# A change to a kernel

A Trainium2 kernel in raw Bass. Each change is traced through the code before it is run; then its result is given, and at the end why.

## The inputs

From the reference program:

~~~python
kernel_name = 'mk_rec_standalone_d1_rec_r8_9c35a6'
_drawn_inputs = setup_inputs
def setup_inputs(seed: int=0):
    np.random.seed(seed)
    _w = jnp.asarray
    def _rec_inputs():
        import jax
        import jax.numpy as jnp
        _rk = jax.random.key(seed)
        r_goods = -6.35064e-05 + 0.99983 * jax.random.normal(jax.random.fold_in(_rk, 1), (2048, 200, 32), jnp.float32)
        r_candidate_ad = -0.00499425 + 1.0058 * jax.random.normal(jax.random.fold_in(_rk, 2), (2048, 32), jnp.float32)
        return (r_goods, r_candidate_ad)
    r_goods, r_candidate_ad = _rec_inputs()
    def _L0_rec_setup():
        import jax, jax.numpy as jnp
        import numpy as np
        B, N, K = (1024, 200, 32)
        HID = 36
        IN_DIM = K * (K + 2)
        key = jax.random.key(seed)
        ks = jax.random.split(key, 4)
        candidate_ad = jax.random.normal(ks[0], (B, K), dtype=jnp.float32)
        goods = jax.random.normal(ks[1], (B, N, K), dtype=jnp.float32)
        W1 = jax.random.normal(ks[2], (IN_DIM, HID), dtype=jnp.float32) * (1.0 / np.sqrt(IN_DIM))
        b1 = jnp.zeros((HID,), dtype=jnp.float32)
        W2 = jax.random.normal(ks[3], (HID, 1), dtype=jnp.float32) * (1.0 / np.sqrt(HID))
        b2 = jnp.zeros((1,), dtype=jnp.float32)
        return {'candidate_ad': candidate_ad, 'goods': goods, 'W1': W1, 'b1': b1, 'W2': W2, 'b2': b2}
    _L0_rec_all = _L0_rec_setup()
    _L0_rec_in = {k: v for k, v in _L0_rec_all.items() if k in ('W1', 'b1', 'W2', 'b2')}
    del _L0_rec_all
    return {'r_goods': r_goods, 'r_candidate_ad': r_candidate_ad, 'L0_rec_W1': _L0_rec_in['W1'], 'L0_rec_b1': _L0_rec_in['b1'], 'L0_rec_W2': _L0_rec_in['W2'], 'L0_rec_b2': _L0_rec_in['b2']}
def setup_inputs(seed=0):
    import zlib
    import numpy as np
    out = dict(_drawn_inputs(seed))
    spreads = {'L0_rec_b1': (0.0, 0.352)}
    factors = {}
    for name, (base, spread) in spreads.items():
        noise = np.random.default_rng([zlib.crc32(name.encode()), seed]).standard_normal(out[name].shape)
        drawn = base * np.exp(spread * noise) if base else spread * noise
        out[name] = jnp.asarray(drawn.astype(out[name].dtype))
    for name, factor in factors.items():
        out[name] = (out[name] * factor).astype(out[name].dtype)
    return out
~~~

## The kernel

This version passes the check below.

~~~python
from contextlib import ExitStack
import concourse.bass as bass
from concourse import mybir
F32 = mybir.dt.float32
BF16 = mybir.dt.bfloat16
ALU = mybir.AluOpType
ACT = mybir.ActivationFunctionType
P = 128
B, N, K, H = 2048, 200, 32, 36
HM = 32
HX = H - HM
UNITS = B // 4
PAIR_U = 8
PAIRS = UNITS // PAIR_U
G_SLOTS = 8
A_SLOTS = 3
LAG = 3
T_MAIN = HM // 4
BANK = 512
STORE = 16
C_W1G = 0
C_W1C = C_W1G + H
C_W1X = C_W1C + HM
C_B1M = C_W1X + 64
C_B1X = C_B1M + 1
C_W2M = C_B1X + 1
C_W2X = C_W2M + 64
C_B2 = C_W2X + 128
C_M1 = C_B2 + 1
C_M2 = C_M1 + 1
C_ALL = C_M2 + 1
def build(nc, goods_t, cand_r, cand_u, w1_outer, small, pick, out_t):
    with ExitStack() as ctx:
        def sb(name, shape, dt=F32):
            return ctx.enter_context(nc.sbuf_tensor(name, shape, dt))
        def ps(name, shape):
            return ctx.enter_context(nc.psum_tensor(name, shape, F32))
        def sem(name):
            return ctx.enter_context(nc.semaphore(name))
        goods = sb("goods", [P, G_SLOTS, PAIR_U, N])
        wm = sb("wm", [P, UNITS, HM])
        wx = sb("wx", [P, UNITS // 2, 3, 16])
        act = sb("act", [P, A_SLOTS, 4, 2 * N])
        actx = sb("actx", [P, A_SLOTS, N])
        consts = sb("consts", [P, C_ALL])
        pick_sb = sb("pick_sb", [P, PAIR_U, P], BF16)
        bias = sb("bias", [P, 4, PAIRS, 2])
        biasx = sb("biasx", [P, PAIRS])
        whole = sb("whole", [P, 2, N])
        rest = sb("rest", [P, N])
        top = sb("top", [P, N], BF16)
        mid = sb("mid", [P, N], BF16)
        stack = sb("stack", [P, 2, N], BF16)
        out_stage = sb("out_stage", [P, UNITS])
        early = act[:, :, :, :].rearrange("p a r n -> p (a r n)")
        cand = early[:, 0:4 * UNITS].rearrange("p (r u) -> p r u", r=4)
        candu = early[:, 4 * UNITS:5 * UNITS]
        w1 = early[:, 5 * UNITS:5 * UNITS + (T_MAIN + 1) * K].rearrange("p (t j) -> p t j", j=K)
        w1g = consts[:, C_W1G:C_W1C]
        w1c = consts[:, C_W1C:C_W1X]
        w1x = consts[:, C_W1X:C_B1M].rearrange("p (s m) -> p s m", s=2)
        b1m = consts[:, C_B1M:C_B1X]
        b1x = consts[:, C_B1X:C_W2M]
        w2m = consts[:, C_W2M:C_W2X].rearrange("p (s m) -> p s m", s=2)
        w2x = consts[:, C_W2X:C_B2].rearrange("p (r m) -> p r m", r=4)
        b2 = consts[:, C_B2:C_M1]
        m1 = consts[:, C_M1:C_M2]
        m2 = consts[:, C_M2:C_ALL]
        z_ps = ps("z_ps", [P, 4, BANK])
        x_ps = ps("x_ps", [P, BANK])
        w_ps = ps("w_ps", [P, BANK])
        s_ps = [ps(f"s_ps{i}", [P, BANK]) for i in range(2)]
        def wb_bank(t, x):
            return z_ps[:, x, :] if t % 2 == 0 else (x_ps, w_ps, s_ps[0], s_ps[1])[x][:, :]
        def wx_block(r, x):
            out = wx[32 * r:32 * r + 32, :, 0::2, HX * r + x]
            return out.rearrange("j (p c) s -> j p s c", c=4)
        def wb_units(x):
            return wb_bank(T_MAIN, x).rearrange("j (p s c) -> j p s c", s=2, c=4)
        consts_loaded = sem("consts_loaded")
        cand_loaded = sem("cand_loaded")
        candu_loaded = sem("candu_loaded")
        w1_loaded = sem("w1_loaded")
        pick_loaded = sem("pick_loaded")
        goods_loaded = [sem(f"goods_loaded{i}") for i in range(G_SLOTS)]
        out_stored = sem("out_stored")
        wx_zeroed = sem("wx_zeroed")
        wb_made = sem("wb_made")
        wb_kept = [sem("wb_kept_act"), sem("wb_kept_dve")]
        bias_made = sem("bias_made")
        bias_kept = sem("bias_kept")
        z_done = sem("z_done")
        x_done = sem("x_done")
        act_done = sem("act_done")
        actx_done = sem("actx_done")
        w_done = sem("w_done")
        w_kept = sem("w_kept")
        part_step = sem("part_step")
        s_done = sem("s_done")
        pooled = sem("pooled")
        block = ctx.enter_context(nc.Block())
        def kept_main(t, x):
            return 2 * t + x // 2 + 1
        KEPT_ALL = 2 * T_MAIN + 8
        @block.sync
        def _(sp):
            sp.dma_start(cand[:, :, :], cand_r[:, :, :]).then_inc(cand_loaded, 16)
            sp.dma_start(candu[:, :], cand_u[:, :]).then_inc(candu_loaded, 16)
            for p in range(PAIRS):
                if p >= G_SLOTS:
                    sp.wait_ge(pooled, 4 * (p - G_SLOTS + 1))
                sp.dma_start(goods[:, p % G_SLOTS, :, :].rearrange("p u n -> p (u n)"),
                             goods_t[:, PAIR_U * N * p:PAIR_U * N * (p + 1)]
                             ).then_inc(goods_loaded[p % G_SLOTS], 16)
                q = p - G_SLOTS
                if q >= 0 and q % STORE == STORE - 1:
                    first = PAIR_U * (q + 1 - STORE)
                    sp.dma_start(out_t[:, first:first + PAIR_U * STORE],
                                 out_stage[:, first:first + PAIR_U * STORE]).then_inc(out_stored, 16)
            sp.wait_ge(pooled, 4 * PAIRS)
            first = PAIR_U * (PAIRS - STORE)
            sp.dma_start(out_t[:, first:], out_stage[:, first:]).then_inc(out_stored, 16)
            sp.wait_ge(out_stored, 16 * (PAIRS // STORE))
        @block.gpsimd
        def _(pool):
            nc.gpsimd.memset(wx[:, :, :, :], 0.0).then_inc(wx_zeroed, 1)
            pool.wait_ge(consts_loaded, 16)
            for q in range(PAIRS):
                pool.wait_ge(w_kept, q + 1)
                nc.gpsimd.tensor_scalar(top[:, :], whole[:, q % 2, :], m1, None, ALU.mult).then_inc(part_step, 1)
                pool.wait_ge(part_step, 4 * q + 1)
                nc.gpsimd.tensor_tensor(rest[:, :], whole[:, q % 2, :], top[:, :], ALU.subtract).then_inc(part_step, 1)
                pool.wait_ge(part_step, 4 * q + 2)
                nc.gpsimd.tensor_scalar(mid[:, :], rest[:, :], m2, None, ALU.mult).then_inc(part_step, 1)
                pool.wait_ge(part_step, 4 * q + 3)
                if q >= 2:
                    pool.wait_ge(s_done, 4 * (q - 1))
                nc.gpsimd.tensor_tensor(stack[:, q % 2, :], rest[:, :], mid[:, :], ALU.subtract).then_inc(part_step, 1)
        @block.tensor
        def _(pe):
            pe.wait_ge(w1_loaded, 16)
            pe.wait_ge(cand_loaded, 16)
            for t in range(T_MAIN + 1):
                for x in range(4):
                    if t >= 2:
                        pe.wait_ge(wb_kept[x % 2], kept_main(t - 2, x))
                    for c in range(4):
                        last = nc.tensor.matmul(wb_bank(t, x)[32 * c:32 * c + 32, :], w1[32 * x:32 * x + 32, t, :],
                                                cand[32 * x:32 * x + 32, c, :], start=True, stop=True)
                    last.then_inc(wb_made, 1)
            pe.wait_ge(consts_loaded, 16)
            pe.wait_ge(wb_kept[0], kept_main(T_MAIN - 1, 0))
            for c in range(4):
                src = cand[0:K, :, :].rearrange("i r (p s c) -> i c r p s", s=2, c=4)
                last = nc.tensor.matmul(x_ps[32 * c:32 * c + 32, :], w1c[0:K, :], src[:, c],
                                        start=True, stop=True)
            last.then_inc(bias_made, 1)
            pe.wait_ge(candu_loaded, 16)
            pe.wait_ge(wb_kept[1], kept_main(T_MAIN - 1, 1))
            for s in range(2):
                for c in range(4):
                    src = candu[:, :].rearrange("i (p s c) -> i s c p", s=2, c=4)
                    last = nc.tensor.matmul(w_ps[32 * c:32 * c + 32, 0:PAIRS], w1x[:, s, :], src[:, s, c],
                                            start=s == 0, stop=s == 1)
            last.then_inc(bias_made, 1)
            pe.wait_ge(wb_kept[0], KEPT_ALL)
            pe.wait_ge(wb_kept[1], KEPT_ALL)
            pe.wait_ge(pick_loaded, 16)
            def products(p):
                pe.wait_ge(goods_loaded[p % G_SLOTS], 16 * (p // G_SLOTS + 1))
                for s in range(2):
                    for r in range(4):
                        if s == 0 and p >= 1:
                            pe.wait_ge(act_done, 4 * (p - 1) + r + 1)
                        for c in range(4):
                            last = nc.tensor.matmul(z_ps[32 * c:32 * c + 32, r, N * s:N * s + N],
                                                    wm[32 * r:32 * r + 32, PAIR_U * p + 4 * s + c, :],
                                                    goods[32 * r:32 * r + 32, p % G_SLOTS, 4 * s + c, :],
                                                    start=True, stop=True)
                        if s == 1:
                            last.then_inc(z_done, 1)
            def products_x(p, s):
                if s == 0:
                    if p == 0:
                        pe.wait_ge(bias_kept, 1)
                    else:
                        pe.wait_ge(actx_done, p)
                for c in range(4):
                    left = wx[:, 4 * p + c, s:s + 2, :].rearrange("p b m -> p (b m)")
                    last = nc.tensor.matmul(x_ps[32 * c:32 * c + 32, 0:N], left,
                                            goods[:, p % G_SLOTS, 4 * s + c, :], start=s == 0, stop=s == 1)
                if s == 1:
                    last.then_inc(x_done, 1)
            def row_sums(p, step):
                if step == 0:
                    if p == 0:
                        pe.wait_ge(bias_kept, 2)
                    else:
                        pe.wait_ge(w_kept, p)
                    pe.wait_ge(act_done, 4 * p + 4)
                if step == 2:
                    pe.wait_ge(actx_done, p + 1)
                for r in range(4):
                    if step < 2:
                        left, right = w2m[:, step, :], act[:, p % A_SLOTS, r, N * step:N * step + N]
                    else:
                        left, right = w2x[:, r, :], actx[:, p % A_SLOTS, :]
                    last = nc.tensor.matmul(w_ps[32 * r:32 * r + 32, 0:N], left, right,
                                            start=step == 0, stop=step == 2)
                if step == 2:
                    last.then_inc(w_done, 1)
            def spread(q, f):
                if f == 0:
                    pe.wait_ge(part_step, 4 * q + 4)
                if 4 * q + f >= 2:
                    pe.wait_ge(pooled, 4 * q + f - 1)
                for i in range(2):
                    v = 2 * f + i
                    last = nc.tensor.matmul(s_ps[f % 2][:, N * i:N * i + N], pick_sb[:, v, :], stack[:, q % 2, :],
                                            start=True, stop=True)
                last.then_inc(s_done, 1)
            for p in range(PAIRS + LAG):
                q = p - LAG
                if p < PAIRS:
                    products(p)
                if q >= 0:
                    spread(q, 0)
                    spread(q, 1)
                if 1 <= p <= PAIRS:
                    for step in range(3):
                        row_sums(p - 1, step)
                if p < PAIRS:
                    products_x(p, 0)
                    products_x(p, 1)
                if q >= 0:
                    spread(q, 2)
                    spread(q, 3)
        @block.scalar
        def _(sc):
            sc.dma_start(w1[:, :, :], w1_outer[:, :, :]).then_inc(w1_loaded, 16)
            sc.dma_start(consts[:, :], small[:, :]).then_inc(consts_loaded, 16)
            sc.dma_start(pick_sb[:, :, :], pick[:, :, :]).then_inc(pick_loaded, 16)
            sc.wait_ge(consts_loaded, 16)
            for t in range(T_MAIN):
                for x in (0, 2):
                    sc.wait_ge(wb_made, 4 * t + x + 1)
                    h = 4 * t + x
                    nc.scalar.activation(wm[:, :, h], wb_bank(t, x), ACT.Identity,
                                         bias=w1g[:, h:h + 1]).then_inc(wb_kept[0], 1)
            sc.wait_ge(wx_zeroed, 1)
            for x in (0, 2):
                sc.wait_ge(wb_made, 4 * T_MAIN + x + 1)
                for r in range(4):
                    rows = slice(32 * r, 32 * r + 32)
                    nc.scalar.activation(wx_block(r, x), wb_units(x)[rows], ACT.Identity,
                                         bias=w1g[rows, HM + x:HM + x + 1]).then_inc(wb_kept[0], 1)
            sc.wait_ge(bias_kept, 2)
            for p in range(PAIRS):
                if p >= A_SLOTS:
                    sc.wait_ge(w_done, p - A_SLOTS + 1)
                for r in range(4):
                    sc.wait_ge(z_done, 4 * p + r + 1)
                    for s in range(2):
                        last = nc.scalar.activation(act[:, p % A_SLOTS, r, N * s:N * s + N],
                                                    z_ps[:, r, N * s:N * s + N], ACT.Sigmoid,
                                                    bias=bias[:, r, p, s:s + 1])
                    last.then_inc(act_done, 1)
                sc.wait_ge(x_done, p + 1)
                nc.scalar.activation(actx[:, p % A_SLOTS, :], x_ps[:, 0:N], ACT.Sigmoid,
                                     bias=biasx[:, p:p + 1]).then_inc(actx_done, 1)
        @block.vector
        def _(dve):
            dve.wait_ge(consts_loaded, 16)
            for t in range(T_MAIN):
                for x in (1, 3):
                    dve.wait_ge(wb_made, 4 * t + x + 1)
                    h = 4 * t + x
                    nc.vector.tensor_scalar(wm[:, :, h], wb_bank(t, x), w1g[:, h:h + 1], None,
                                            ALU.add).then_inc(wb_kept[1], 1)
            dve.wait_ge(wx_zeroed, 1)
            for x in (1, 3):
                dve.wait_ge(wb_made, 4 * T_MAIN + x + 1)
                for r in range(4):
                    rows = slice(32 * r, 32 * r + 32)
                    nc.vector.tensor_scalar(wx_block(r, x), wb_units(x)[rows],
                                            w1g[rows, HM + x:HM + x + 1], None, ALU.add).then_inc(wb_kept[1], 1)
            dve.wait_ge(bias_made, 1)
            nc.vector.tensor_scalar(bias[:, :, :, :].rearrange("p r q s -> p (r q s)"), x_ps[:, :], b1m, None,
                                    ALU.add).then_inc(bias_kept, 1)
            dve.wait_ge(bias_made, 2)
            nc.vector.tensor_scalar(biasx[:, :], w_ps[:, 0:PAIRS], b1x, None, ALU.add).then_inc(bias_kept, 1)
            def keep(p):
                dve.wait_ge(w_done, p + 1)
                if p >= 2:
                    dve.wait_ge(part_step, 4 * (p - 2) + 2)
                nc.vector.tensor_scalar(whole[:, p % 2, :], w_ps[:, 0:N], b2, None, ALU.add).then_inc(w_kept, 1)
            def pool_units(q, f):
                dve.wait_ge(s_done, 4 * q + f + 1)
                for i in range(2):
                    v = 2 * f + i
                    u = PAIR_U * q + v
                    last = nc.vector.tensor_tensor_reduce(
                        goods[:, q % G_SLOTS, v, :], s_ps[f % 2][:, N * i:N * i + N], goods[:, q % G_SLOTS, v, :],
                        1.0, 0.0, ALU.mult, ALU.add, out_stage[:, u:u + 1])
                last.then_inc(pooled, 1)
            for p in range(PAIRS + LAG):
                q = p - LAG
                if q >= 0:
                    pool_units(q, 0)
                    pool_units(q, 1)
                if 1 <= p <= PAIRS:
                    keep(p - 1)
                if q >= 0:
                    pool_units(q, 2)
                    pool_units(q, 3)
def kernel(r_goods, r_candidate_ad, L0_rec_W1, L0_rec_b1, L0_rec_W2, L0_rec_b2):
    import numpy as np
    import concourse.bacc as bacc
    from concourse.bass_utils import run_bass_kernel_spmd
    f32 = np.float32
    w1 = np.asarray(L0_rec_W1)
    b1 = np.asarray(L0_rec_b1)
    w2 = np.asarray(L0_rec_W2)[:, 0]
    w1_cand, w1_goods, w1_out = w1[:K], w1[K:2 * K], w1[2 * K:].reshape(K, K, H)
    goods = np.asarray(r_goods).reshape(UNITS, 4, N, K)
    goods_t = np.ascontiguousarray(goods.transpose(1, 3, 0, 2)).reshape(P, UNITS * N)
    by_unit = np.asarray(r_candidate_ad).reshape(UNITS, 4, K).transpose(1, 2, 0)
    cand_u = np.ascontiguousarray(by_unit).reshape(P, UNITS)
    cand_r = np.ascontiguousarray(np.tile(by_unit.transpose(1, 0, 2), (4, 1, 1)))
    w1_outer = np.ascontiguousarray(
        w1_out.reshape(K, K, T_MAIN + 1, 4).transpose(3, 0, 2, 1)).reshape(P, T_MAIN + 1, K)
    small = np.zeros((P, C_ALL), f32)
    small[:, C_W1G:C_W1C] = np.tile(w1_goods, (4, 1))
    small[:, C_W1C:C_W1X] = np.tile(w1_cand[:, :HM], (4, 1))
    w1x = np.zeros((4, K, 2, 2, 4, HX), f32)
    w2m = np.zeros((4, HM, 2, 32), f32)
    w2x = np.zeros((4, 2, 4, HX, 4, 32), f32)
    masks = np.zeros((4, 32, 2), f32)
    pick = np.zeros((4, 32, PAIR_U, 4, 32), mybir.dt.np(BF16))
    for r in range(4):
        for s in range(2):
            w1x[r, :, s, s, r, :] = w1_cand[:, HM:]
            for c in range(4):
                v = 4 * s + c
                w2m[c, :, s, 3 * v:3 * v + 3] = w2[:HM, None]
                w2x[c, s, r, :, r, 3 * v:3 * v + 3] = w2[HM:, None]
                pick[r, 3 * v:3 * v + 3, v, r, :] = 1.0
                masks[r, 3 * v + 1:3 * v + 3, 0] = 1.0
                masks[r, 3 * v + 2, 1] = 1.0
    small[:, C_W1X:C_B1M] = w1x.reshape(P, 64)
    small[:, C_B1M] = np.tile(b1[:HM], 4)
    small[:, C_B1X] = np.tile(b1[HM:], 32)
    small[:, C_W2M:C_W2X] = w2m.reshape(P, 64)
    small[:, C_W2X:C_B2] = w2x.reshape(P, 128)
    small[:, C_B2] = np.asarray(L0_rec_b2)[0]
    small[:, C_M1:C_ALL] = masks.reshape(P, 2)
    nc = bacc.Bacc("TRN2", target_bir_lowering=False, num_devices=1)
    arrays, args = {}, []
    for name, a in (("goods_t", goods_t), ("cand_r", cand_r), ("cand_u", cand_u), ("w1_outer", w1_outer),
                    ("small", small), ("pick", pick.reshape(P, PAIR_U, P))):
        arrays[name] = a
        args.append(nc.dram_tensor(name, a.shape, mybir.dt.from_np(a.dtype), kind="ExternalInput").ap())
    out_t = nc.dram_tensor("out_t", (P, UNITS), F32, kind="ExternalOutput").ap()
    build(nc, *args, out_t)
    r = run_bass_kernel_spmd(nc, [arrays], core_ids=[0])
    got = np.asarray(r.results[0]["out_t"]).reshape(4, K, UNITS).transpose(2, 0, 1)
    return np.ascontiguousarray(got.reshape(B, K))
~~~

## The check

Each version is built for the chip and then run in the instruction-level simulator with its race detector on. The run must end, and the outputs must be finite and agree with the reference within bounds. A version can fail by a data race, a semaphore race, a deadlock, NaN or inf, wrong values, a read of memory that it has not written, or a refusal by the build. The simulator fills memory that was never written with NaN and refuses most reads of bytes that still belong to an earlier tile.

## Change 1, to the kernel above

~~~diff
--- before.py
+++ after.py
@@ -12,12 +12,14 @@
 UNITS = B // 4
 PAIR_U = 8
 PAIRS = UNITS // PAIR_U
-G_SLOTS = 8
+G_SLOTS = 7
 A_SLOTS = 3
 LAG = 3
 T_MAIN = HM // 4
 BANK = 512
 STORE = 16
+WX_CHUNK = 8
+WX_AHEAD = 2
 C_W1G = 0
 C_W1C = C_W1G + H
 C_W1X = C_W1C + HM
@@ -39,6 +41,8 @@
             return ctx.enter_context(nc.semaphore(name))
         goods = sb("goods", [P, G_SLOTS, PAIR_U, N])
         wm = sb("wm", [P, UNITS, HM])
+        wxd = sb("wxd", [P, UNITS // 2, 2, HX])
+        warm = sb("warm", [P, 1])
         wx = sb("wx", [P, UNITS // 2, 3, 16])
         act = sb("act", [P, A_SLOTS, 4, 2 * N])
         actx = sb("actx", [P, A_SLOTS, N])
@@ -70,13 +74,15 @@
         x_ps = ps("x_ps", [P, BANK])
         w_ps = ps("w_ps", [P, BANK])
         s_ps = [ps(f"s_ps{i}", [P, BANK]) for i in range(2)]
-        def wb_bank(t, x):
-            return z_ps[:, x, :] if t % 2 == 0 else (x_ps, w_ps, s_ps[0], s_ps[1])[x][:, :]
-        def wx_block(r, x):
-            out = wx[32 * r:32 * r + 32, :, 0::2, HX * r + x]
-            return out.rearrange("j (p c) s -> j p s c", c=4)
+        def wb_bank(i, x):
+            return z_ps[:, x, :] if i % 2 == 0 else (x_ps, w_ps, s_ps[0], s_ps[1])[x][:, :]
+        STEPS = [T_MAIN] + list(range(T_MAIN))
+        def wxd_units(x):
+            return wxd[:, :, :, x].rearrange("j (p c) s -> j p s c", c=4)
         def wb_units(x):
-            return wb_bank(T_MAIN, x).rearrange("j (p s c) -> j p s c", s=2, c=4)
+            return wb_bank(0, x).rearrange("j (p s c) -> j p s c", s=2, c=4)
+        def wm_units(h):
+            return wm[:, :, h]
         consts_loaded = sem("consts_loaded")
         cand_loaded = sem("cand_loaded")
         candu_loaded = sem("candu_loaded")
@@ -84,7 +90,8 @@
         pick_loaded = sem("pick_loaded")
         goods_loaded = [sem(f"goods_loaded{i}") for i in range(G_SLOTS)]
         out_stored = sem("out_stored")
-        wx_zeroed = sem("wx_zeroed")
+        warm_set = sem("warm_set")
+        wx_step = sem("wx_step")
         wb_made = sem("wb_made")
         wb_kept = [sem("wb_kept_act"), sem("wb_kept_dve")]
         bias_made = sem("bias_made")
@@ -99,13 +106,17 @@
         s_done = sem("s_done")
         pooled = sem("pooled")
         block = ctx.enter_context(nc.Block())
-        def kept_main(t, x):
-            return 2 * t + x // 2 + 1
-        KEPT_ALL = 2 * T_MAIN + 8
+        def kept(i, x):
+            return 2 * i + x // 2 + 1
+        KEPT_ALL = 2 * (T_MAIN + 1)
+        def laid_out(k):
+            return 1 + 4 * (k + 1)
         @block.sync
         def _(sp):
             sp.dma_start(cand[:, :, :], cand_r[:, :, :]).then_inc(cand_loaded, 16)
             sp.dma_start(candu[:, :], cand_u[:, :]).then_inc(candu_loaded, 16)
+            sp.wait_ge(w1_loaded, 16)
+            sp.wait_ge(consts_loaded, 16)
             for p in range(PAIRS):
                 if p >= G_SLOTS:
                     sp.wait_ge(pooled, 4 * (p - G_SLOTS + 1))
@@ -123,7 +134,18 @@
             sp.wait_ge(out_stored, 16 * (PAIRS // STORE))
         @block.gpsimd
         def _(pool):
-            nc.gpsimd.memset(wx[:, :, :, :], 0.0).then_inc(wx_zeroed, 1)
+            nc.gpsimd.memset(wx[:, :, :, :], 0.0).then_inc(wx_step, 1)
+            def lay_out(k):
+                of = slice(4 * WX_CHUNK * k, 4 * WX_CHUNK * (k + 1))
+                for r in range(4):
+                    rows = slice(32 * r, 32 * r + 32)
+                    nc.gpsimd.tensor_copy(wx[rows, of, 0::2, HX * r:HX * r + HX], wxd[rows, of, :, :]).then_inc(wx_step, 1)
+                    pool.wait_ge(wx_step, 4 * k + r + 2)
+            pool.wait_ge(wx_step, 1)
+            pool.wait_ge(wb_kept[0], kept(0, 2))
+            pool.wait_ge(wb_kept[1], kept(0, 3))
+            for k in range(WX_AHEAD):
+                lay_out(k)
             pool.wait_ge(consts_loaded, 16)
             for q in range(PAIRS):
                 pool.wait_ge(w_kept, q + 1)
@@ -136,36 +158,43 @@
                 if q >= 2:
                     pool.wait_ge(s_done, 4 * (q - 1))
                 nc.gpsimd.tensor_tensor(stack[:, q % 2, :], rest[:, :], mid[:, :], ALU.subtract).then_inc(part_step, 1)
+                k = q // WX_CHUNK + WX_AHEAD
+                if q % WX_CHUNK == 0 and k < PAIRS // WX_CHUNK:
+                    pool.wait_ge(part_step, 4 * q + 4)
+                    lay_out(k)
         @block.tensor
         def _(pe):
             pe.wait_ge(w1_loaded, 16)
             pe.wait_ge(cand_loaded, 16)
-            for t in range(T_MAIN + 1):
+            def step(i):
                 for x in range(4):
-                    if t >= 2:
-                        pe.wait_ge(wb_kept[x % 2], kept_main(t - 2, x))
+                    if i == 1 and x < 2:
+                        pe.wait_ge(bias_kept, x + 1)
+                    if i >= 2:
+                        pe.wait_ge(wb_kept[x % 2], kept(i - 2, x))
                     for c in range(4):
-                        last = nc.tensor.matmul(wb_bank(t, x)[32 * c:32 * c + 32, :], w1[32 * x:32 * x + 32, t, :],
+                        last = nc.tensor.matmul(wb_bank(i, x)[32 * c:32 * c + 32, :],
+                                                w1[32 * x:32 * x + 32, STEPS[i], :],
                                                 cand[32 * x:32 * x + 32, c, :], start=True, stop=True)
                     last.then_inc(wb_made, 1)
+            step(0)
             pe.wait_ge(consts_loaded, 16)
-            pe.wait_ge(wb_kept[0], kept_main(T_MAIN - 1, 0))
             for c in range(4):
                 src = cand[0:K, :, :].rearrange("i r (p s c) -> i c r p s", s=2, c=4)
                 last = nc.tensor.matmul(x_ps[32 * c:32 * c + 32, :], w1c[0:K, :], src[:, c],
                                         start=True, stop=True)
             last.then_inc(bias_made, 1)
             pe.wait_ge(candu_loaded, 16)
-            pe.wait_ge(wb_kept[1], kept_main(T_MAIN - 1, 1))
             for s in range(2):
                 for c in range(4):
                     src = candu[:, :].rearrange("i (p s c) -> i s c p", s=2, c=4)
                     last = nc.tensor.matmul(w_ps[32 * c:32 * c + 32, 0:PAIRS], w1x[:, s, :], src[:, s, c],
                                             start=s == 0, stop=s == 1)
             last.then_inc(bias_made, 1)
+            for i in range(1, T_MAIN + 1):
+                step(i)
             pe.wait_ge(wb_kept[0], KEPT_ALL)
             pe.wait_ge(wb_kept[1], KEPT_ALL)
-            pe.wait_ge(pick_loaded, 16)
             def products(p):
                 pe.wait_ge(goods_loaded[p % G_SLOTS], 16 * (p // G_SLOTS + 1))
                 for s in range(2):
@@ -173,17 +202,18 @@
                         if s == 0 and p >= 1:
                             pe.wait_ge(act_done, 4 * (p - 1) + r + 1)
                         for c in range(4):
+                            u = PAIR_U * p + 4 * s + c
                             last = nc.tensor.matmul(z_ps[32 * c:32 * c + 32, r, N * s:N * s + N],
-                                                    wm[32 * r:32 * r + 32, PAIR_U * p + 4 * s + c, :],
+                                                    wm[32 * r:32 * r + 32, u, :],
                                                     goods[32 * r:32 * r + 32, p % G_SLOTS, 4 * s + c, :],
                                                     start=True, stop=True)
                         if s == 1:
                             last.then_inc(z_done, 1)
             def products_x(p, s):
                 if s == 0:
-                    if p == 0:
-                        pe.wait_ge(bias_kept, 1)
-                    else:
+                    if p % WX_CHUNK == 0:
+                        pe.wait_ge(wx_step, laid_out(p // WX_CHUNK))
+                    if p >= 1:
                         pe.wait_ge(actx_done, p)
                 for c in range(4):
                     left = wx[:, 4 * p + c, s:s + 2, :].rearrange("p b m -> p (b m)")
@@ -193,9 +223,7 @@
                     last.then_inc(x_done, 1)
             def row_sums(p, step):
                 if step == 0:
-                    if p == 0:
-                        pe.wait_ge(bias_kept, 2)
-                    else:
+                    if p >= 1:
                         pe.wait_ge(w_kept, p)
                     pe.wait_ge(act_done, 4 * p + 4)
                 if step == 2:
@@ -210,6 +238,8 @@
                 if step == 2:
                     last.then_inc(w_done, 1)
             def spread(q, f):
+                if q == 0 and f == 0:
+                    pe.wait_ge(pick_loaded, 16)
                 if f == 0:
                     pe.wait_ge(part_step, 4 * q + 4)
                 if 4 * q + f >= 2:
@@ -240,20 +270,15 @@
             sc.dma_start(w1[:, :, :], w1_outer[:, :, :]).then_inc(w1_loaded, 16)
             sc.dma_start(consts[:, :], small[:, :]).then_inc(consts_loaded, 16)
             sc.dma_start(pick_sb[:, :, :], pick[:, :, :]).then_inc(pick_loaded, 16)
+            sc.wait_ge(warm_set, 1)
+            nc.scalar.activation(warm[:, :], warm[:, :], ACT.Sigmoid)
             sc.wait_ge(consts_loaded, 16)
-            for t in range(T_MAIN):
+            for i, t in enumerate(STEPS):
                 for x in (0, 2):
-                    sc.wait_ge(wb_made, 4 * t + x + 1)
+                    sc.wait_ge(wb_made, 4 * i + x + 1)
                     h = 4 * t + x
-                    nc.scalar.activation(wm[:, :, h], wb_bank(t, x), ACT.Identity,
-                                         bias=w1g[:, h:h + 1]).then_inc(wb_kept[0], 1)
-            sc.wait_ge(wx_zeroed, 1)
-            for x in (0, 2):
-                sc.wait_ge(wb_made, 4 * T_MAIN + x + 1)
-                for r in range(4):
-                    rows = slice(32 * r, 32 * r + 32)
-                    nc.scalar.activation(wx_block(r, x), wb_units(x)[rows], ACT.Identity,
-                                         bias=w1g[rows, HM + x:HM + x + 1]).then_inc(wb_kept[0], 1)
+                    out, src = (wxd_units(x), wb_units(x)) if i == 0 else (wm_units(h), wb_bank(i, x))
+                    nc.scalar.activation(out, src, ACT.Identity, bias=w1g[:, h:h + 1]).then_inc(wb_kept[0], 1)
             sc.wait_ge(bias_kept, 2)
             for p in range(PAIRS):
                 if p >= A_SLOTS:
@@ -270,25 +295,20 @@
                                      bias=biasx[:, p:p + 1]).then_inc(actx_done, 1)
         @block.vector
         def _(dve):
+            nc.vector.memset(warm[:, :], 0.0).then_inc(warm_set, 1)
             dve.wait_ge(consts_loaded, 16)
-            for t in range(T_MAIN):
+            for i, t in enumerate(STEPS):
                 for x in (1, 3):
-                    dve.wait_ge(wb_made, 4 * t + x + 1)
+                    dve.wait_ge(wb_made, 4 * i + x + 1)
                     h = 4 * t + x
-                    nc.vector.tensor_scalar(wm[:, :, h], wb_bank(t, x), w1g[:, h:h + 1], None,
-                                            ALU.add).then_inc(wb_kept[1], 1)
-            dve.wait_ge(wx_zeroed, 1)
-            for x in (1, 3):
-                dve.wait_ge(wb_made, 4 * T_MAIN + x + 1)
-                for r in range(4):
-                    rows = slice(32 * r, 32 * r + 32)
-                    nc.vector.tensor_scalar(wx_block(r, x), wb_units(x)[rows],
-                                            w1g[rows, HM + x:HM + x + 1], None, ALU.add).then_inc(wb_kept[1], 1)
-            dve.wait_ge(bias_made, 1)
-            nc.vector.tensor_scalar(bias[:, :, :, :].rearrange("p r q s -> p (r q s)"), x_ps[:, :], b1m, None,
-                                    ALU.add).then_inc(bias_kept, 1)
-            dve.wait_ge(bias_made, 2)
-            nc.vector.tensor_scalar(biasx[:, :], w_ps[:, 0:PAIRS], b1x, None, ALU.add).then_inc(bias_kept, 1)
+                    out, src = (wxd_units(x), wb_units(x)) if i == 0 else (wm_units(h), wb_bank(i, x))
+                    nc.vector.tensor_scalar(out, src, w1g[:, h:h + 1], None, ALU.add).then_inc(wb_kept[1], 1)
+                if i == 0:
+                    dve.wait_ge(bias_made, 1)
+                    nc.vector.tensor_scalar(bias[:, :, :, :].rearrange("p r q s -> p (r q s)"), x_ps[:, :], b1m,
+                                            None, ALU.add).then_inc(bias_kept, 1)
+                    dve.wait_ge(bias_made, 2)
+                    nc.vector.tensor_scalar(biasx[:, :], w_ps[:, 0:PAIRS], b1x, None, ALU.add).then_inc(bias_kept, 1)
             def keep(p):
                 dve.wait_ge(w_done, p + 1)
                 if p >= 2:
~~~

### Trace

1. Hunks in order.
- `G_SLOTS` 8 to 7; new `WX_CHUNK = 8`, `WX_AHEAD = 2`.
- New SBUF tensors `wxd` [P,256,2,4] and `warm` [P,1].
- `wb_bank(i, x)` indexed by step; `STEPS = [8,0,...,7]`; views `wxd_units`, `wb_units` (banks of step 0), `wm_units`.
- `wx_zeroed` replaced by `warm_set`, `wx_step`; `kept`, `KEPT_ALL = 18`, `laid_out(k) = 4k+5`.
- SP waits on `w1_loaded`, `consts_loaded` before the goods loads.
- Pool: `lay_out(k)` copies `wxd` into `wx`, two chunks up front, the others inside the q loop.
- PE: `step(0)`, bias matmuls, `step(1..8)`; `pick_loaded` moves into `spread`; `products_x` waits `wx_step`; the `bias_kept` waits leave `products_x` and `row_sums`.
- ACT: a Sigmoid on `warm`; one loop over `STEPS`.
- DVE: memset of `warm`; one loop; bias evacuation at i == 0.

2. Does SBUF fit? Bytes per partition before: goods 51200, wm 65536, wx 49152, act 19200, actx 2400, consts 1060 (C_ALL = 265), pick_sb 2048, bias 2048, biasx 256, whole 1600, rest 800, top 400, mid 400, stack 800, out_stage 2048: 198948. After: goods 44800 (-6400), wxd 256×2×4×4 = 8192, warm 4: 200744. The Trainium skill, "SBUF — State Buffer", gives about 208 KiB (212992 bytes) usable on trn2, so some 12 KB is left.

3. `G_SLOTS = 7` on SP. At p=7 the wait is `pooled >= 4`, all four `pool_units(0, f)`, before slot 0 is reloaded. PE waits `goods_loaded[p % 7] >= 16*(p//7+1)`: p=7 gives slot 0, 32; p=63 gives slot 0, 160, the tenth load of that slot. Each reload follows the pooling of the earlier load, so one DMA per semaphore is in flight. Stores: q = p-7 reaches 56, so q = 15, 31, 47 store, each after `pooled >= 4(q+1)`; the tail makes four, matching `out_stored >= 64`. Can it stall? The load of p needs pooling of p-7, finished in loop trip p-4, ahead of `products(p)`.

4. SP's new waits: both semaphores come from DMAs issued at the head of the ACT queue, behind no wait. They are met.

5. Weight steps and banks. Even i uses `z_ps[:, x, :]`, odd i uses `x_ps, w_ps, s_ps[0], s_ps[1]`. ACT increments `wb_kept[0]` twice per step (x=0,2), DVE `wb_kept[1]` twice (x=1,3). `kept(i,x) = 2i + x//2 + 1`: i=2, x=0 waits `kept(0,0) = 1`, ACT's read of `z_ps[:,0]`; i=3, x=3 waits `kept(1,3) = 4`, DVE's read of `s_ps[1]`; i=8, x=2 waits `kept(6,2) = 14`. Nine steps give 18 each, equal to `KEPT_ALL`. Readers wait `wb_made >= 4i+x+1`, the count after that bank's four matmuls; i=8, x=3 gives 36, the total.

6. Values. Step 0 uses `w1[.., 8, :]` and `h = 32+x`, within `w1g`'s 36 columns. Step i ≥ 1 uses t = i-1 on both sides, with `h = 4t+x` into `wm[:, :, h]`. Matmul and evacuation agree.

7. Bias matmuls now sit after `step(0)`. `x_ps` and `w_ps` have no earlier user, so the dropped `wb_kept` waits guard nothing. Does `step(1)` overwrite them early? `pe.wait_ge(bias_kept, x + 1)` for x=0 follows DVE's read of `x_ps`, for x=1 its read of `w_ps`. Is there a cycle? DVE needs `wb_made` 2 and 4, then `bias_made` 1 and 2, all issued by PE before `step(1)`; none. ACT reads `x_ps` at i=1 after `wb_made >= 5`, which follows `bias_kept >= 1`, so ACT and DVE do not meet in that bank. Every group opens with `start=True`.

8. Removed waits at p == 0. `products_x(0,0)` writes `x_ps`, `row_sums(0,0)` writes `w_ps`. Their last readers are ACT at i=7, x=0 (count 15) and DVE at i=7, x=1 (count 15), both under `KEPT_ALL`. `s_ps` and `z_ps` are covered by the same two waits. `early` aliases `act`: ACT's first write to `act` follows `z_done >= 1`, a matmul issued after every read of `cand`, `candu`, `w1`; the Trainium skill, "PSUM — Partial Sum Buffer", states that matmuls complete in program order. `pick_sb` is read only in `spread`, and `spread(0,0)` comes first and holds the wait.

9. Who writes `wxd` before Pool reads it? `wxd_units(x)` has shape [128,64,2,4], the same as `wb_units(x)`; x = 0..3 fills all four columns on all partitions. Pool waits `wb_kept[0] >= kept(0,2) = 2` and `wb_kept[1] >= kept(0,3) = 2`, which count both writes of each engine. ACT and DVE write different fp32 elements, the interleaving `wm` also has.

10. `lay_out(k)` shapes. `of` spans 32 indices: k=0 gives 0:32, k=7 gives 224:256, the end. `wx[rows, of, 0::2, 4r:4r+4]` is [32,32,2,4], equal to `wxd[rows, of, :, :]`. Element `wxd[j, 4p+c, s, x]` lands in `wx[j, 4p+c, 2s, 4r+x]`, the target of the old `wx_block(r, x)`. Both operands are fp32 SBUF, three free dims, same start partition 32r, so GpSimd touches no PSUM.

11. `wx_step` counts. Memset gives 1, and `pool.wait_ge(wx_step, 1)` orders it before the first copy. Copy (k,r) gives 4k+r+2, the value waited on right after it. Chunks run in order: k=0,1 up front, then q=0 gives k=2, q=8 k=3, q=40 k=7; q=48 gives k=8, refused by `k < 8`. PE at p=0 waits 5, p=8 waits 9, p=56 waits `laid_out(7) = 33`, the final count. Since each copy is waited on, a count names exactly those copies. PE at pair p reads indices 4p..4p+3, in chunk p//8, while Pool writes a later chunk: disjoint bytes.

12. Can chunk k come too late? It is laid at q = 8(k-2) and needed at p = 8k; Pool's trip q needs only `w_kept >= q+1` and `s_done >= 4(q-1)`, produced in PE trips q+1 and q+1 or earlier... `spread(q-2, 3)` runs in trip q+1, far ahead of q+16. Neighbours on Pool: `pool.wait_ge(part_step, 4q+4)` precedes the copies, and the next `top` write follows that wait, so `top`, `rest`, `mid` stay ordered.

13. `warm`. DVE memsets it, ACT waits `warm_set >= 1`, then reads and writes it in one instruction. Nothing else touches `warm`, so the missing increment leaves no dependent access. Sigmoid(0) is finite. The call passes no `bias`; how the builder supplies the default is not in the printed lines. The Trainium skill, "ScalarE: Activation LUTs", allows immediate scale and bias and says the back end places table loads as needed.

14. Weighing. No certain fault was found: counts, banks, shapes and space all close. The riskiest new access is PE's read of `wx` in `products_x` against Pool's chunked copies, closed by `pe.wait_ge(wx_step, laid_out(p // WX_CHUNK))`; next is the reuse of `x_ps` and `w_ps`, closed by `pe.wait_ge(bias_kept, x + 1)`. Residual doubt lies with the builder's handling of the default bias and the GpSimd copy. The version should pass.

Verdict before the run: it passes the check (chance of passing: 82 in 100).

### Result

The version passed the check. It also gave the right result on a Trainium2 chip.

## Why change 1 passed

A near version failed with a data race:

~~~text
RaceCondition: Serialization hazard (Pool instruction with Q7 core 0 reading SBUF partitions 32-47 then Pool instruction with Q7 core 2 reading SBUF partitions 32-47): the earlier instruction is Pool instruction #11 and engine Pool is only synchronized with Pool instructions through #9 when the current instruction issues; two Q7 cores both reading, or both writing, the same 16 SBUF partitions at the same time can corrupt data and hang the Pool engine (seen on trn2 hardware). Make the Pool engine wait for the earlier instruction's completion before it issues the current one.
Earlier instruction:
[cut]
~~~

From that version to this one:

~~~diff
--- before.py
+++ after.py
@@ -141,4 +141,5 @@
                     rows = slice(32 * r, 32 * r + 32)
                     nc.gpsimd.tensor_copy(wx[rows, of, 0::2, HX * r:HX * r + HX], wxd[rows, of, :, :]).then_inc(wx_step, 1)
+                    pool.wait_ge(wx_step, 4 * k + r + 2)
             pool.wait_ge(wx_step, 1)
             pool.wait_ge(wb_kept[0], kept(0, 2))
@@ -160,4 +161,5 @@
                 k = q // WX_CHUNK + WX_AHEAD
                 if q % WX_CHUNK == 0 and k < PAIRS // WX_CHUNK:
+                    pool.wait_ge(part_step, 4 * q + 4)
                     lay_out(k)
         @block.tensor
~~~

The version holds because consecutive Pool instructions with different start partitions are kept apart by completion waits. The rule comes from the message: two Q7 cores both reading, or both writing, the same 16 SBUF partitions at once is a hazard. Cores count from the operand's start partition. The copy with `rows` 32:64 therefore reads partitions 32-47 on core 0, while a 128-partition instruction reads them on core 2.

In the near version, the memset and eight copies come first, and the `top` instruction of q = 0 already follows them behind only `consts_loaded` and `w_kept`. Later, `lay_out(2)` follows `nc.gpsimd.tensor_tensor(stack[:, q % 2, :], ...)` with no wait. Afterwards the `top` instruction of the next q follows the copies behind only `w_kept`. The message puts core 0 first and core 2 second. The pair is likely an r=1 copy among the first eight, followed by q = 0's full-width `tensor_scalar(top[:, :], ...)`, though the cut text does not name it.

`pool.wait_ge(wx_step, 4 * k + r + 2)` makes every copy complete before Pool issues anything else, which closes that pair. `pool.wait_ge(part_step, 4 * q + 4)` closes the reverse order, the `stack` instruction followed by the copies. A version with only one of the two waits is not run. The Trainium skill, "GPSIMD Engine Reference", also states that consecutive Pool instructions are no barrier between cores.

The trace in hindsight. Steps 11 and 12 decided it: they counted `wx_step` to 33 and found both Pool waits. They credited those waits with exact counts and data ordering, and missed the hazard of two Q7 cores on the same partitions. Step 14 therefore ranked PE's read of `wx` as riskiest, not Pool's neighbours. Step 2 is false in its count: `C_ALL` is 329, not 265, so `consts` takes 1316 bytes and the totals are 199204 before and 201000 after; about 12 KB is still left. Step 13 rested on the builder's default `bias`, which no printed line shows. The pass settles that doubt, the GpSimd copy's legality and the 201000-byte fit; the chip run gave the right result.

To carry over. When a change adds Pool instructions whose operands start at partitions other than 0, check that a wait or an explicit drain for the earlier one's completion separates each from the Pool instructions before and after it that have another start partition and read, or write, the same 16 partitions as it does, even when both only read and the bytes are disjoint.
